# A change to a kernel

A Trainium2 kernel in raw Bass. Each change is traced through the code before it is run; then its result is given, and at the end why.

## The inputs

From the reference program:

~~~python
kernel_name = 'mk_vit_tower_postln_d1_tok_img256_r4_409163'
~~~

The reference program's inputs, by name, type and shape:

~~~text
x: float32 [8, 64, 128, 64]
L0_tok_W: float32 [64, 1152]
L0_ffn_router_w: float32 [8, 64]
L0_ffn_w1: float32 [8, 64, 64]
L0_ffn_b1: float32 [8, 64]
L0_ffn_w2: float32 [8, 64, 64]
L0_ffn_b2: float32 [8, 64]
~~~

## The kernel

This version passes the check below.

~~~python
import math
from contextlib import ExitStack
import numpy as np
import concourse.bass as bass
from concourse import mybir
F32 = mybir.dt.float32
F16 = mybir.dt.float16
BF16 = mybir.dt.bfloat16
ALU = mybir.AluOpType
ACT = mybir.ActivationFunctionType
AX = mybir.AxisListType
B, C, T, V = 8, 64, 128, 64
PATCH, STRIDE = 16, 8
NP = (T + STRIDE - PATCH) // STRIDE + 1
NM = T // STRIDE
NF = 2 * (PATCH // 2 + 1)
D = 64
E = 8
HALF = STRIDE // 2
BP = B // 2
NT = BP * NP
NTOK = 128 * NT
QC = 1024
NQ = NTOK // QC
PAIRS = NT // 2
START = (3, 8, 13)
EARLY = len(START)
LATE_SPLITS = {2: 5, 6: 6, 10: 7}
NS = NQ * NT
NC = NQ * PAIRS
SLOT_BANK = (0, 2, 6)
def slot_of(s):
    q = s // NT
    return (s - NT) % 3 if 0 < q < NQ - 1 else s % 2
def slot_before(s):
    for r in range(s - 1, -1, -1):
        if slot_of(r) == slot_of(s):
            return r
    return -1
NPAIR = E // 2
G = 8
NG = NT // G
CH = 4
NCH = G // CH
WIDE = NPAIR * 128 + E + D
XR = 3
XLEN = NM * HALF * V
CONSTS = 128 + HALF * NF + E + D + 2 * G
def constants():
    c = np.zeros((128, CONSTS + NPAIR * 128), np.float32)
    c[:, 0:128] = np.eye(128)
    for half in range(2):
        for s in range(HALF):
            for f in range(PATCH // 2 + 1):
                a = 2 * math.pi * f * (HALF * half + s) / PATCH
                c[64 * half:64 * half + 64, 128 + NF * s + f] = math.cos(a) / math.sqrt(PATCH)
                c[64 * half:64 * half + 64, 128 + NF * s + NF // 2 + f] = -math.sin(a) / math.sqrt(PATCH)
    at = 128 + HALF * NF
    c[:, at:at + E] = np.arange(E) - E
    at += E
    for row in range(128):
        c[row, at + row % 64] = 1.0
    at += D
    c[:, at:at + G] = -0.5
    c[:, at + G:at + 2 * G] = math.e
    for e in range(E):
        for part in range(2):
            c[part * E + e, CONSTS + 64 * e:CONSTS + 64 * e + 64] = 1.0
    return c
def tower(nc, x, W, router_w, w1, b1, w2, b2, consts, out):
    ctx = ExitStack()
    with ctx:
        def sb(name, shape, dt):
            return ctx.enter_context(nc.sbuf_tensor(name, shape, dt))
        def sem(name):
            return ctx.enter_context(nc.semaphore(name))
        cst = sb("cst", [128, CONSTS], F32)
        ident = cst[:, 0:128]
        dft = cst[:, 128:128 + HALF * NF].rearrange("p (s g) -> p s g", s=HALF)
        at = 128 + HALF * NF
        enum = cst[:, at:at + E]
        at += E
        both = cst[:, at:at + D]
        minus_half = cst[:, at + D:at + D + G]
        euler = cst[:, at + D + G:at + D + 2 * G]
        ident16 = sb("ident16", [128, 128], F16)
        sel = sb("sel", [2 * E, NPAIR * 128], F16)
        weff = sb("weff", [128, HALF, 128], F32)
        xedge = sb("xedge", [128, B, V], F32)
        ring = sb("ring", [128, XR * XLEN], F32)
        xring = ring[:, :].rearrange("p (r m s v) -> p r m s v", r=XR, m=NM, s=HALF)
        probs = ring[:, 0:4 * QC].rearrange("p (i q) -> p i q", i=4)
        probs_lo = ring[:, 4 * QC:6 * QC].bitcast(F16).rearrange("p (i q) -> p i q", i=4)
        sums = sb("sums", [128, B * (NM + 1) * V], F32)
        prod = sums[:, :].rearrange("p (b m c v) -> p b m c v", b=BP, m=NM + 1, c=2)
        outT = sums[:, 0:NTOK]
        wres = sums[:, (NQ - 1) * QC:(NQ - 1) * QC + 2 * WIDE].rearrange("p (i k) -> p i k", i=2)
        big = sb("big", [128, NTOK], F32)
        hilo, lohi = (big[:, i * NTOK // 2:(i + 1) * NTOK // 2].bitcast(F16) for i in range(2))
        h = sb("h", [128, NT, D], F32)
        f = sb("f", [128, NT, D], F32)
        wraw = f[0:D, 0:2 * NF, :].rearrange("o (g h) c -> o g h c", h=2)
        wdft = [h[:, NF * s:NF * s + NF, :] for s in range(3)] + [f[:, 2 * NF:3 * NF, :]]
        wpar = f[:, 3 * NF:3 * NF + 2 * HALF, :].rearrange("p (i s) o -> p i s o", i=2)
        fs = sb("fs", [128, NT, 2 * D], F16)
        sel_f = fs[0:2 * E, 0:2 * NPAIR * 128 // (2 * D), :].rearrange("p j o -> p (j o)").bitcast(F32)
        squares = sb("squares", [128, 2, G, D], F32)
        wpad = sb("wpad", [128, 128], F32)
        stat = sb("stat", [128, 8, NT], F32)
        rowsum = sb("rowsum", [128, NQ * NT], F32)
        rtmp = sb("rtmp", [128, 12, G * E], F32)
        rsmall = sb("rsmall", [128, 8, G], F32)
        wall = sb("wall", [128, WIDE], F32)
        wp = sb("wp", [128, 3, WIDE], BF16)
        w2s = sb("w2s", [128, NPAIR, D], F32)
        b1s = sb("b1s", [128, NPAIR], F32)
        hT = hilo
        combT = sb("combT", [2 * E, 2, G * 128], F16)
        late = ring[:, 0:15 * 512].rearrange("p (i t) -> p i t", t=512)
        hid, hidc, yT = late[:, 0:4], late[:, 4:8], late[:, 8:10]
        sq_o = late[:, 13, :].rearrange("p (j o) -> p j o", o=D)
        att, sq_g, sq_h = wall[:, 0:G * D].rearrange("p (j o) -> p j o", o=D), squares[:, 0], squares[:, 1]
        combine = late[:, 14, :].bitcast(F16)[:, 0:2 * G * 2 * E].rearrange("p (i j e) -> p i j e", i=2, e=2 * E)
        ps = ctx.enter_context(nc.psum_tensor("ps", [128, 4096], F32))
        def bank(i, n=1):
            return ps[:, 512 * i:512 * (i + n)]
        s_cst, s_self, s_wg, s_xe, s_w, s_w1r = (sem(n) for n in ("s_cst", "s_self", "s_wg", "s_xe", "s_w", "s_w1r"))
        s_xb = [sem(f"s_x{i}") for i in range(XR)]
        s_id16, s_zero, s_split, s_wp = (sem(n) for n in ("s_id16", "s_zero", "s_split", "s_wp"))
        s_wfold, s_weff, s_fold, s_sqf, s_wpad = (sem(n) for n in ("s_wfold", "s_weff", "s_fold", "s_sqf", "s_wpad"))
        s_prod, s_prodev, s_tr, s_h, s_pad, s_padev = (sem(n) for n in ("s_prod", "s_prodev", "s_tr", "s_h", "s_pad", "s_padev"))
        s_ss, s_rt, s_fs, s_ftr, s_ftev, s_ftev2 = (sem(n) for n in ("s_ss", "s_rt", "s_fs", "s_ftr", "s_ftev", "s_ftev2"))
        s_sc, s_pr, s_lo, s_ph, s_pv, s_oev = (sem(n) for n in ("s_sc", "s_pr", "s_lo", "s_ph", "s_pv", "s_oev"))
        (s_at, s_att, s_g, s_gsq, s_ss1, s_rn, s_gn, s_res, s_mean, s_cen, s_hsq, s_var, s_rstd, s_ln, s_hhi, s_hs,
         s_htr, s_htev, s_lg, s_gap, s_route, s_centred, s_exp, s_comb, s_ctr, s_cev, s_up, s_gelu, s_ex, s_hc, s_dn, s_yev, s_y, s_z,
         s_mean2, s_cen2, s_osq, s_var2, s_rstd2, s_fin, s_out) = (sem(n) for n in (
             "s_at", "s_att", "s_g", "s_gsq", "s_ss1", "s_rn", "s_gn", "s_res", "s_mean", "s_cen", "s_hsq", "s_var",
             "s_rstd", "s_ln", "s_hhi", "s_hs", "s_htr", "s_htev", "s_lg", "s_gap", "s_route", "s_centred", "s_exp", "s_comb", "s_ctr",
             "s_cev", "s_up", "s_gelu", "s_ex", "s_hc", "s_dn", "s_yev", "s_y", "s_z", "s_mean2", "s_cen2", "s_osq",
             "s_var2", "s_rstd2", "s_fin", "s_out"))
        s_ch = [sem(f"s_ch{i}") for i in range(2)]
        block = ctx.enter_context(nc.Block())
        def chained(eng, s, base=0):
            n = [0]
            def then(ins):
                n[0] += 1
                ins.then_inc(s, 1)
                eng.wait_ge(s, base + n[0])
            return then
        x_h = x.rearrange("b c (m h s) v -> b h c m (s v)", m=NM, h=2)
        out_t = out.rearrange("(bp b2) (v n) o -> bp b2 v n o", b2=2, n=NP)
        @block.sync
        def _(sp):
            for half in range(2):
                sp.dma_start(wraw[:, :, half, :], W.rearrange("o (g c) -> o g c", c=C)).then_inc(s_wg, 16)
            for b in range(B):
                for half in range(2):
                    if b >= XR:
                        sp.wait_ge(s_prod, b - XR + 1)
                    sp.dma_start(xring[64 * half:64 * half + 64, b % XR, :, :, :].rearrange("p m s v -> p m (s v)"),
                                 x_h[b, half]).then_inc(s_xb[b % XR], 16)
            for g in range(NG):
                sp.wait_ge(s_fin, g + 1)
                n0 = g * G % NP
                for b2 in range(2):
                    sp.dma_start(out_t[g * G // NP, b2, :, n0:n0 + G, :],
                                 h[64 * b2:64 * b2 + 64, g * G:(g + 1) * G, :]).then_inc(s_out, 16)
            sp.wait_ge(s_out, 16 * 2 * NG)
        @block.gpsimd
        def _(pool):
            pool.memset(wall[:, :], 0.0).then_inc(s_zero, 1)
            pool.wait_ge(s_zero, 1)
            for half in range(2):
                rows = slice(64 * half, 64 * half + 64)
                pool.dma_start(xedge[rows], x[:, :, T - 1, :].rearrange("b c v -> c b v")).then_inc(s_xe, 16)
                pool.dma_start(wall[rows, 0:512].rearrange("p (e k) -> p e k", e=E),
                               w1.rearrange("e d k -> d e k")).then_inc(s_w, 16)
                with nc.allow_non_contiguous_dma(reason="512 floats"):
                    pool.dma_start(wall[rows, 512:512 + E], router_w.rearrange("e d -> d e")).then_inc(s_w, 16)
                pool.dma_start(wall[half * E:half * E + E, 512 + E:], b2).then_inc(s_w, 16)
                pool.dma_start(w2s[rows], w2[half:E:2].rearrange("i k o -> k i o")).then_inc(s_w1r, 16)
                with nc.allow_non_contiguous_dma(reason="512 floats"):
                    pool.dma_start(b1s[rows], b1[half:E:2].rearrange("i k -> k i")).then_inc(s_w1r, 16)
            pool.wait_ge(s_cst, 16)
            nc.gpsimd.tensor_copy(ident16[:, :], ident).then_inc(s_id16, 1)
            pool.wait_ge(s_self, 16)
            nc.gpsimd.tensor_copy(sel[:, :], sel_f).then_inc(s_id16, 1)
            gt = nc.gpsimd.tensor_tensor
            def sl(n):
                return slice(n * G, n * G + G)
            for i in range(NG):
                pool.wait_ge(s_ss, i + 1)
                gt(stat[:, 2, sl(i)], stat[:, 1, sl(i)], minus_half, ALU.pow).then_inc(s_rt, 1)
            pool.wait_ge(s_w, 96)
            then = chained(pool, s_split)
            then(nc.gpsimd.tensor_copy(wp[:, 0, :], wall[:, :]))
            then(gt(wres[:, 0, :], wall[:, :], wp[:, 0, :], ALU.subtract))
            then(nc.gpsimd.tensor_copy(wp[:, 1, :], wres[:, 0, :]))
            then(gt(wres[:, 1, :], wres[:, 0, :], wp[:, 1, :], ALU.subtract))
            nc.gpsimd.tensor_copy(wp[:, 2, :], wres[:, 1, :]).then_inc(s_wp, 1)
            def wide(v):
                return v.unsqueeze(2).to_broadcast([128, G, D])
            def rsqrt(dst, src, n):
                return gt(stat[:, dst, sl(n)], stat[:, src, sl(n)], minus_half, ALU.pow)
            def exponential(q):
                pool.wait_ge(s_gap, q + 1)
                gt(rsmall[:, 3, :], euler, rsmall[:, 2, :], ALU.pow).then_inc(s_exp, 1)
            def centre(y):
                pool.wait_ge(s_mean, y + 1)
                gt(h[:, sl(y), :], h[:, sl(y), :], wide(stat[:, 2, sl(y)]), ALU.subtract).then_inc(s_cen, 1)
            def attention_scale(x):
                pool.wait_ge(s_ss1, x + 1)
                rsqrt(1, 0, x).then_inc(s_rn, 1)
            def residual(x):
                pool.wait_ge(s_gn, x + 1)
                gt(h[:, sl(x), :], h[:, sl(x), :], f[:, sl(x), :], ALU.add).then_inc(s_res, 1)
            def deviation(y):
                pool.wait_ge(s_var, y + 1)
                rsqrt(7, 3, y).then_inc(s_rstd, 1)
            def low_half(y):
                pool.wait_ge(s_hhi, y + 1)
                gt(fs[:, sl(y), D:2 * D], h[:, sl(y), :], fs[:, sl(y), 0:D], ALU.subtract).then_inc(s_hs, 1)
            for t in range(PAIRS):
                for i in range(EARLY):
                    at = t - START[i]
                    if at == 4:
                        attention_scale(i)
                        pool.wait_ge(s_rn, i + 1)
                        gt(f[:, sl(i), :], f[:, sl(i), :], wide(stat[:, 1, sl(i)]), ALU.mult).then_inc(s_gn, 1)
                        residual(i)
                    if at == 6 and i < EARLY - 1:
                        centre(i)
                    if at == 9 and i < EARLY - 1:
                        deviation(i)
                        pool.wait_ge(s_rstd, i + 1)
                        gt(h[:, sl(i), :], h[:, sl(i), :], wide(stat[:, 7, sl(i)]), ALU.mult).then_inc(s_ln, 1)
                    if at == 12 and i < EARLY - 1:
                        low_half(i)
                    if at == 19 and i == 0:
                        exponential(0)
            def elementwise(x, y, q, z):
                if y < NG:
                    centre(y)
                if z >= 1:
                    pool.wait_ge(s_var2, z)
                    rsqrt(7, 3, z - 1).then_inc(s_rstd2, 1)
                if x < NG:
                    attention_scale(x)
                if y < NG:
                    deviation(y)
                if q < NG:
                    exponential(q)
                if y < NG:
                    low_half(y)
                if x < NG:
                    residual(x)
                if z >= 1:
                    pool.wait_ge(s_rstd2, z)
                    gt(h[:, sl(z - 1), :], h[:, sl(z - 1), :], wide(stat[:, 7, sl(z - 1)]), ALU.mult).then_inc(s_fin, 1)
                if 0 <= z < NG:
                    pool.wait_ge(s_mean2, z + 1)
                    gt(h[:, sl(z), :], h[:, sl(z), :], wide(stat[:, 2, sl(z)]), ALU.subtract).then_inc(s_cen2, 1)
            for g in range(0, NG + 2):
                elementwise(g + 3, g + 2, g + 1, g - 1)
        @block.tensor
        def _(pe):
            mm = nc.tensor.matmul
            pe.wait_ge(s_cst, 16)
            pe.wait_ge(s_wg, 32)
            for g in range(NF):
                last = mm(ps[:, D * g:D * g + D], wraw[:, g, :, :].rearrange("o h c -> o (h c)"), ident[0:D, 0:D],
                          is_transpose=True, start=True, stop=True)
            last.then_inc(s_wfold, 1)
            pe.wait_ge(s_weff, 1)
            def products(b):
                pe.wait_ge(s_xb[b % XR], 32 * (b // XR + 1))
                if b >= 2:
                    pe.wait_ge(s_prodev, b - 1)
                for q in range(2):
                    for s in range(HALF):
                        last = mm(bank(2 * (b % 2) + q).rearrange("p (m v) -> p m v", v=V), weff[:, s, :],
                                  xring[:, b % XR, 8 * q:8 * q + 8, s, :], start=(s == 0), stop=(s == HALF - 1))
                last.then_inc(s_prod, 1)
            def tokens(i):
                bp, n0 = i // 2, 8 * (i % 2)
                pe.wait_ge(s_prodev, 2 * bp + 2)
                pe.wait_ge(s_padev, 1)
                if i >= 1:
                    pe.wait_ge(s_h, i)
                for k in range(8):
                    for s in range(2):
                        last = mm(bank(4 + s)[:, 64 * k:64 * k + 64],
                                  prod[64 * s:64 * s + 64, bp, n0 + k + s, :, :].rearrange("p c v -> p (c v)"),
                                  ident[64 * s:64 * s + 64, 64 * s:64 * s + 64], is_transpose=True, start=True, stop=True)
                last.then_inc(s_tr, 1)
            def split_transposes(i):
                pe.wait_ge(s_fs, i + 1)
                if i >= 1:
                    pe.wait_ge(s_ftev2, i)
                for k in range(8):
                    last = mm(bank(6).bitcast(F16)[:, 128 * k:128 * k + 128], fs[:, 8 * i + k, :], ident16[:, :],
                              is_transpose=True, start=True, stop=True)
                last.then_inc(s_ftr, 1)
                if i >= 1:
                    pe.wait_ge(s_ftev, i)
                for k in range(8):
                    for rows in (0, 64):
                        last = mm(bank(7).bitcast(F16)[rows:rows + 64, 128 * k:128 * k + 128],
                                  fs[:, 8 * i + k, 64 - rows:128 - rows], ident16[:, :], is_transpose=True,
                                  start=True, stop=True)
                last.then_inc(s_ftr, 1)
            for b in range(B):
                products(b)
                if b == 1:
                    pe.wait_ge(s_xe, 32)
                    pe.wait_ge(s_wpad, 1)
                    mm(bank(7).rearrange("p (b v) -> p b v", v=V), wpad[:, :], xedge[:, :, :],
                       start=True, stop=True).then_inc(s_pad, 1)
                if b >= 2:
                    tokens(b - 2)
                if b >= 4:
                    if b == 4:
                        pe.wait_ge(s_id16, 2)
                    split_transposes(b - 4)
            tokens(B - 2)
            split_transposes(4)
            tokens(B - 1)
            pe.wait_ge(s_prodev, B)
            def cross_scores(s):
                k, q0 = s % NT, s // NT * QC
                if slot_before(s) >= 0:
                    pe.wait_ge(s_pr, slot_before(s) + 1)
                for half in range(2):
                    mm(bank(SLOT_BANK[slot_of(s)] + half), hilo[:, 128 * k:128 * k + 128],
                       lohi[:, q0 + 512 * half:q0 + 512 * half + 512], start=True, stop=False, skip_group_check=True)
            def high_scores(s):
                k, q0 = s % NT, s // NT * QC
                for half, of in enumerate((hilo, lohi)):
                    rows = slice(64 * half, 64 * half + 64)
                    last = mm(bank(SLOT_BANK[slot_of(s)] + half), of[rows, 128 * k:128 * k + 128],
                              of[rows, q0 + 512 * half:q0 + 512 * half + 512], start=False, stop=True,
                              skip_group_check=True)
                last.then_inc(s_sc, 1)
            def weighted_high(c):
                pe.wait_ge(s_pr, 2 * c + 2)
                if c % PAIRS == 0 and c > 0:
                    pe.wait_ge(s_oev, c // PAIRS)
                for s in (2 * c, 2 * c + 1):
                    for half in range(2):
                        last = mm(bank(4 + half), fs[:, s % NT, :],
                                  probs[:, s % 4, :].bitcast(BF16)[:, 1024 * half + 1:1024 * half + 1024:2],
                                  start=(s % NT == 0), stop=False, skip_group_check=True)
                last.then_inc(s_ph, 1)
            def weighted_low(c):
                pe.wait_ge(s_lo, 2 * c + 2)
                for half in range(2):
                    for e in range(2):
                        s = 2 * c + e
                        last = mm(bank(4 + half)[64 * e:64 * e + 64, :], fs[:, s % NT, 0:64],
                                  probs_lo[:, s % 4, 512 * half:512 * half + 512],
                                  start=False, stop=(s % NT >= NT - 2), skip_group_check=True)
                last.then_inc(s_pv, 1)
            def attention_tokens(x, k0=0, k1=G):
                if x >= 1 and k0 == 0:
                    pe.wait_ge(s_att, x)
                for k in range(k0, k1):
                    last = mm(bank(6)[:, D * k:D * k + D], outT[:, 128 * (G * x + k):128 * (G * x + k) + 128], both,
                              start=True, stop=True)
                if k1 == G:
                    last.then_inc(s_at, 1)
            def token_transposes(y):
                pe.wait_ge(s_hs, y + 1)
                if y >= 1:
                    pe.wait_ge(s_centred, y)
                if y >= 2:
                    pe.wait_ge(s_cev, y - 1)
                for k in range(G):
                    last = mm(bank(7).bitcast(F16)[:, 128 * k:128 * k + 128], fs[:, G * y + k, :], ident16[:, :],
                              is_transpose=True, start=True, stop=True)
                last.then_inc(s_htr, 1)
            def router_logits(y):
                pe.wait_ge(s_wp, 1)
                pe.wait_ge(s_htev, y + 1)
                if y >= 1:
                    pe.wait_ge(s_cev, y)
                for k in range(G):
                    for part in range(3):
                        last = mm(bank(7)[:, E * k:E * k + E], hT[:, 128 * (G * y + k):128 * (G * y + k) + 128],
                                  wp[:, part, 512:512 + E], start=(part == 0), stop=(part == 2))
                last.then_inc(s_lg, 1)
            def combine_transposes(y):
                pe.wait_ge(s_comb, y + 1)
                pe.wait_ge(s_htev, min(y + 2, NG))
                for k in range(G):
                    last = mm(bank(7).bitcast(F16)[0:2 * E, 128 * k:128 * k + 128], combine[:, y % 2, k, :],
                              ident16[:, :], is_transpose=True, start=True, stop=True)
                last.then_inc(s_ctr, 1)
            def up(u):
                n, i = u // NPAIR, u % NPAIR
                if u >= 2:
                    pe.wait_ge(s_gelu, u - 1)
                for part in range(3):
                    last = mm(bank(u % 2), wp[:, part, 128 * i:128 * i + 128], hT[:, 512 * n:512 * n + 512],
                              start=(part == 0), stop=(part == 2))
                last.then_inc(s_up, 1)
            def beside(t):
                for i in range(EARLY):
                    at = t - START[i]
                    if at == -1:
                        attention_tokens(i)
                    if at == 12 and i == EARLY - 1:
                        attention_tokens(i + 1)
                    if at == 15 and i < EARLY - 1:
                        token_transposes(i)
                    if at == 17 and i == 0:
                        router_logits(i)
                    if at == 25 and i == 0:
                        combine_transposes(i)
                if t == PAIRS - 1:
                    pe.wait_ge(s_pr, NQ * NT - 1)
                    up(0)
                    up(1)
            for c in range(NC + 2):
                q, t = c // PAIRS, c % PAIRS
                boundary = c >= 2 and c < NC and t == 1
                if q == NQ - 1 and t >= 1 or c == NC:
                    if c == NC - PAIRS + 1:
                        pe.wait_ge(s_pr, NS - NT)
                    beside(c - 1 - (NQ - 1) * PAIRS)
                if 1 <= c < PAIRS and t - 1 in LATE_SPLITS:
                    split_transposes(LATE_SPLITS[t - 1])
                if c == 1:
                    pe.wait_ge(s_h, NG)
                if c < PAIRS and t % 4 == 0:
                    pe.wait_ge(s_ftev, t // 4 + 1)
                    pe.wait_ge(s_ftev2, t // 4 + 1)
                if boundary:
                    weighted_low(c - 2)
                if c < NC:
                    for s in (2 * c, 2 * c + 1):
                        cross_scores(s)
                    for s in (2 * c, 2 * c + 1):
                        high_scores(s)
                if c >= 2 and not boundary:
                    weighted_low(c - 2)
                if 1 <= c <= NC:
                    weighted_high(c - 1)
            pe.wait_ge(s_w1r, 64)
            def expand(u):
                n, i = u // NPAIR, u % NPAIR
                pe.wait_ge(s_cev, n // NCH + 1)
                if u >= 2:
                    pe.wait_ge(s_hc, u - 1)
                t0 = 512 * (n % NCH)
                mm(bank(2 + u % 2), sel[:, 128 * i:128 * i + 128], combT[:, n // NCH % 2, t0:t0 + 512],
                   start=True, stop=True).then_inc(s_ex, 1)
            def down(u):
                n, i = u // NPAIR, u % NPAIR
                if u == 0:
                    pe.wait_ge(s_oev, NQ)
                if i == 0 and n >= 1:
                    pe.wait_ge(s_yev, n)
                pe.wait_ge(s_hc, u + 2)
                for e in range(2):
                    last = mm(bank(4)[64 * e:64 * e + 64, :], w2s[:, i + e, :], hidc[:, (u + e) % 4, :],
                              start=(i == 0), stop=False, skip_group_check=True)
                if i == 2:
                    t0 = 512 * (n % NCH)
                    for part in range(3):
                        e = part % 2
                        last = mm(bank(4)[64 * e:64 * e + 64, :], wp[0:2 * E, part, 512 + E:],
                                  combT[:, n // NCH % 2, t0:t0 + 512], start=False, stop=(part > 0),
                                  skip_group_check=True)
                last.then_inc(s_dn, 1)
            def result(n):
                pe.wait_ge(s_yev, n + 1)
                if n >= 1:
                    pe.wait_ge(s_z, n)
                for k in range(CH):
                    last = mm(bank(5)[:, 128 * k:128 * k + 128], yT[:, n % 2, 128 * k:128 * k + 128], ident,
                              is_transpose=True, start=True, stop=True)
                last.then_inc(s_y, 1)
            for g in range(NG + 1):
                for s in range(8):
                    u = 8 * g + s
                    if 2 <= u < 8 * NG:
                        up(u)
                    if 1 <= u <= 8 * NG:
                        expand(u - 1)
                    if u >= 4 and u % 2 == 0 and u - 4 < 8 * NG:
                        down(u - 4)
                    if u >= 7 and u % 4 == 3 and (u - 7) // 4 < 2 * NG:
                        result((u - 7) // 4)
                    if s >= 4 and g + 4 < NG:
                        attention_tokens(g + 4, 2 * s - 8, 2 * s - 6)
                    if s == 7 and 0 <= g + 2 < NG:
                        token_transposes(g + 2)
                    if s == 0 and 1 <= g < NG:
                        combine_transposes(g)
                    if s == 1 and g + 1 < NG:
                        router_logits(g + 1)
        @block.scalar
        def _(act):
            a = nc.scalar.activation
            act.dma_start(cst[:, :], consts[:, 0:CONSTS]).then_inc(s_cst, 16)
            act.dma_start(sel_f, consts[0:2 * E, CONSTS:]).then_inc(s_self, 16)
            def h_squares(i):
                act.wait_ge(s_h, i + 1)
                if i >= 2:
                    act.wait_ge(s_ss, i - 1)
                a(squares[:, i % 2], h[:, G * i:G * i + G, :], ACT.Square).then_inc(s_sqf, 1)
            def split_out(i):
                act.wait_ge(s_ftr, 2 * i + 2)
                a(lohi[:, 1024 * i:1024 * i + 1024], bank(7).bitcast(F16), ACT.Copy).then_inc(s_ftev, 1)
            for b in range(B):
                act.wait_ge(s_prod, b + 1)
                a(prod[:, b // 2, 0:NM, b % 2, :], bank(2 * (b % 2), 2).rearrange("p (m v) -> p m v", v=V),
                  ACT.Copy).then_inc(s_prodev, 1)
                if b == 1:
                    act.wait_ge(s_pad, 1)
                    a(prod[:, :, NM, :, :], bank(7).rearrange("p (b c v) -> p b c v", c=2, v=V),
                      ACT.Copy).then_inc(s_padev, 1)
                if b >= 2:
                    h_squares(b - 2)
                if b >= 4:
                    split_out(b - 4)
            h_squares(B - 2)
            split_out(4)
            h_squares(B - 1)
            def sl(n):
                return slice(n * G, n * G + G)
            def attended_squared(x):
                act.wait_ge(s_g, x + 1)
                a(sq_g, f[:, sl(x), :], ACT.Square).then_inc(s_gsq, 1)
            def centred_squared(y):
                act.wait_ge(s_cen, y + 1)
                a(sq_h, h[:, sl(y), :], ACT.Square).then_inc(s_hsq, 1)
            def high_half(y):
                act.wait_ge(s_ln, y + 1)
                a(fs[:, sl(y), 0:D], h[:, sl(y), :], ACT.Copy).then_inc(s_hhi, 1)
            def transposed_out(y):
                act.wait_ge(s_htr, y + 1)
                a(hT[:, 1024 * y:1024 * y + 1024], bank(7).bitcast(F16), ACT.Copy).then_inc(s_htev, 1)
            def combine_out(g):
                act.wait_ge(s_ctr, g + 1)
                if g >= 2:
                    act.wait_ge(s_y, 2 * g - 2)
                a(combT[:, g % 2, :], bank(7).bitcast(F16)[0:2 * E, :], ACT.Copy).then_inc(s_cev, 1)
            def beside(t):
                for i in range(EARLY):
                    at = t - START[i]
                    if at == 25 and i == 0:
                        combine_out(i)
                    if at == 2:
                        attended_squared(i)
                    if at == 8 and i < EARLY - 1:
                        centred_squared(i)
                    if at == 12 and i < EARLY - 1:
                        high_half(i)
                    if at == 15 and i < EARLY - 1:
                        transposed_out(i)
            for s in range(NS):
                q, k = s // NT, s % NT
                if q == 0 and k % 2 == 0 and k // 2 - 1 in LATE_SPLITS:
                    split_out(LATE_SPLITS[k // 2 - 1])
                act.wait_ge(s_sc, s + 1)
                if s >= 4:
                    act.wait_ge(s_ph, s // 2 - 1)
                    act.wait_ge(s_lo, s - 3)
                a(probs[:, s % 4, :], bank(SLOT_BANK[slot_of(s)], 2), ACT.Exp,
                  accum_out=rowsum[:, s:s + 1]).then_inc(s_pr, 1)
                if q == NQ - 1 and k % 2:
                    beside(k // 2)
            act.wait_ge(s_w1r, 64)
            act.wait_ge(s_pv, NQ * PAIRS - 1)
            for g in range(NG + 2):
                for s in range(8):
                    u, x, y, z = 8 * g + s, g + 3, g + 2, g - 1
                    if u < 8 * NG:
                        act.wait_ge(s_up, u + 1)
                        if u >= 4:
                            act.wait_ge(s_hc, u - 3)
                        a(hid[:, u % 4, :], bank(u % 2), ACT.Gelu, bias=b1s[:, u % 4:u % 4 + 1]).then_inc(s_gelu, 1)
                    if s == 0 and 1 <= g < NG:
                        combine_out(g)
                    if u >= 6 and u % 4 == 2 and (u - 6) // 4 < 2 * NG:
                        n = (u - 6) // 4
                        act.wait_ge(s_dn, 2 * n + 2)
                        if n >= 2:
                            act.wait_ge(s_y, n - 1)
                        a(yT[:, n % 2, :], bank(4), ACT.Copy).then_inc(s_yev, 1)
                    if s == 1 and x < NG:
                        attended_squared(x)
                    if s == 1 and y < NG:
                        centred_squared(y)
                    if s == 5 and y < NG:
                        high_half(y)
                    if s == 7 and y < NG:
                        transposed_out(y)
                    if s == 0 and 0 <= z - 1 < NG:
                        act.wait_ge(s_cen2, z)
                        a(sq_o, h[:, sl(z - 1), :], ACT.Square).then_inc(s_osq, 1)
        @block.vector
        def _(dve):
            tt, ts, cp, red = nc.vector.tensor_tensor, nc.vector.tensor_scalar, nc.vector.tensor_copy, nc.vector.tensor_reduce
            stt = nc.vector.scalar_tensor_tensor
            def wide(v, n, d=D):
                return v.unsqueeze(2).to_broadcast([128, n, d])
            dve.wait_ge(s_wfold, 1)
            raw = ps[:, 0:NF * D].rearrange("p (g o) -> p g o", o=D)
            for s in range(HALF):
                tt(wdft[s], raw, wide(dft[:, s, :], NF), ALU.mult).then_inc(s_fold, 1)
            for s in range(HALF):
                dve.wait_ge(s_fold, s + 1)
                by_f = wdft[s].rearrange("p (r f) o -> p o r f", r=2)
                for odd in range(2):
                    last = red(wpar[:, odd, s, :], by_f[:, :, :, odd::2], AX.XY, ALU.add)
            last.then_inc(s_fold, 1)
            dve.wait_ge(s_fold, HALF + 1)
            tt(weff[:, :, 0:D], wpar[:, 0], wpar[:, 1], ALU.add)
            tt(weff[:, :, D:2 * D], wpar[:, 0], wpar[:, 1], ALU.subtract).then_inc(s_weff, 1)
            dve.wait_ge(s_weff, 1)
            red(wpad[:, :], weff[:, :, :].rearrange("p s k -> p k s"), AX.X, ALU.add).then_inc(s_wpad, 1)
            then = chained(dve, s_ch[0])
            def tokens_out(i):
                dve.wait_ge(s_tr, i + 1)
                red(h[:, 8 * i:8 * i + 8, :], bank(4, 2).rearrange("p (s n o) -> p n o s", s=2, o=D),
                    AX.X, ALU.add).then_inc(s_h, 1)
            def norms(i):
                sl = slice(G * i, G * i + G)
                dve.wait_ge(s_sqf, i + 1)
                then(red(stat[:, 0, sl], squares[:, i % 2], AX.X, ALU.add))
                ts(stat[:, 1, sl], stat[:, 0, sl], 1e-24, None, ALU.max).then_inc(s_ss, 1)
            def normed(i):
                sl = slice(G * i, G * i + G)
                dve.wait_ge(s_rt, i + 1)
                then(tt(f[:, sl, :], h[:, sl, :], wide(stat[:, 2, sl], G), ALU.mult))
                then(cp(fs[:, sl, 0:D], f[:, sl, :]))
                tt(fs[:, sl, D:2 * D], f[:, sl, :], fs[:, sl, 0:D], ALU.subtract).then_inc(s_fs, 1)
            def splits_out(i):
                dve.wait_ge(s_ftr, 2 * i + 1)
                cp(hilo[:, 1024 * i:1024 * i + 1024], bank(6).bitcast(F16)).then_inc(s_ftev2, 1)
            for b in range(2, B):
                tokens_out(b - 2)
                if b >= 4:
                    splits_out(b - 4)
                norms(b - 2)
                normed(b - 2)
            tokens_out(B - 2)
            splits_out(4)
            norms(B - 2)
            tokens_out(B - 1)
            normed(B - 2)
            norms(B - 1)
            normed(B - 1)
            def low_part(s):
                dve.wait_ge(s_pr, s + 1)
                if s >= 4:
                    dve.wait_ge(s_pv, s // 2 - 1)
                tt(probs_lo[:, s % 4, :], probs[:, s % 4, :], probs[:, s % 4, :].bitcast(BF16)[:, 1:2 * QC:2],
                   ALU.subtract).then_inc(s_lo, 1)
            def sums_out(q):
                dve.wait_ge(s_pv, (q + 1) * PAIRS)
                cp(outT[:, q * QC:q * QC + QC], bank(4, 2)).then_inc(s_oev, 1)
            then = chained(dve, s_ch[1])
            def shares(n0, n1):
                t = slice(n0 * G, n1 * G)
                then(red(stat[:, 4, t], rowsum[:, :].rearrange("p (q k) -> p k q", q=NQ)[:, t, :], AX.X, ALU.add))
                then(nc.vector.reciprocal(stat[:, 5, t], stat[:, 4, t]))
                then(ts(stat[:, 6, t], stat[:, 5, t], 1.0 - 0.8, None, ALU.mult))
            def sl(n):
                return slice(n * G, n * G + G)
            def attended(x):
                dve.wait_ge(s_at, x + 1)
                tt(att, bank(6).rearrange("p (j o) -> p j o", o=D), wide(stat[:, 6, sl(x)], G),
                   ALU.mult).then_inc(s_att, 1)
                dve.wait_ge(s_att, x + 1)
                stt(f[:, sl(x), :], f[:, sl(x), :], 0.8, att, ALU.mult, ALU.add).then_inc(s_g, 1)
            def attended_squares(x):
                dve.wait_ge(s_gsq, x + 1)
                then(red(stat[:, 5, sl(x)], sq_g, AX.X, ALU.add))
                ts(stat[:, 0, sl(x)], stat[:, 5, sl(x)], 1e-24, None, ALU.max).then_inc(s_ss1, 1)
            def attended_normed(x):
                dve.wait_ge(s_rn, x + 1)
                tt(f[:, sl(x), :], f[:, sl(x), :], wide(stat[:, 1, sl(x)], G), ALU.mult).then_inc(s_gn, 1)
            def mean(n, ready, done):
                dve.wait_ge(*ready)
                then(red(stat[:, 5, sl(n)], h[:, sl(n), :], AX.X, ALU.add))
                ts(stat[:, 2, sl(n)], stat[:, 5, sl(n)], 1.0 / D, None, ALU.mult).then_inc(done, 1)
            def variance(n, squares, ready, done):
                dve.wait_ge(*ready)
                then(red(stat[:, 5, sl(n)], squares, AX.X, ALU.add))
                ts(stat[:, 3, sl(n)], stat[:, 5, sl(n)], 1.0 / D, 1e-5, ALU.mult, ALU.add).then_inc(done, 1)
            def scaled(n, ready, done):
                dve.wait_ge(*ready)
                tt(h[:, sl(n), :], h[:, sl(n), :], wide(stat[:, 7, sl(n)], G), ALU.mult).then_inc(done, 1)
            def by_tile(v):
                return v.rearrange("p (t e) -> p t e", e=E)
            def R(i):
                return by_tile(rtmp[:, i, :])
            def of_tile(i):
                return wide(rsmall[:, i, :], G, E)
            numbers = enum.unsqueeze(1).to_broadcast([128, G, E])
            STEPS = 14
            ORDER = (0, 1, 2, 3, 4, 5, 6, 8, 7, 9, 10, 11, 12, 13)
            NEEDS = {1: 0, 2: 1, 3: 2, 4: 3, 5: 4, 6: 5, 7: 6, 9: 8, 10: 7, 11: 10, 12: 11, 13: 12, 14: 13}
            def logits_out(y):
                dve.wait_ge(s_lg, y + 1)
                logits = by_tile(bank(7)[:, 0:G * E])
                then(red(rsmall[:, 0, :], logits, AX.X, ALU.max))
                tt(R(0), logits, of_tile(0), ALU.subtract).then_inc(s_centred, 1)
            def route(y, step):
                if step in NEEDS:
                    dve.wait_ge(s_route, STEPS * y + ORDER.index(NEEDS[step]) + 1)
                else:
                    dve.wait_ge(s_centred, y + 1)
                if step == 0:
                    stt(R(2), R(0), 0.0, numbers, ALU.is_equal, ALU.mult).then_inc(s_route, 1)
                if step == 1:
                    red(rsmall[:, 1, :], R(2), AX.X, ALU.min).then_inc(s_route, 1)
                if step == 2:
                    tt(R(3), numbers, of_tile(1), ALU.is_equal).then_inc(s_route, 1)
                if step == 3:
                    stt(R(4), R(3), -1e30, R(0), ALU.mult, ALU.add).then_inc(s_route, 1)
                if step == 4:
                    red(rsmall[:, 2, :], R(4), AX.X, ALU.max).then_inc(s_gap, 1)
                    dve.wait_ge(s_gap, y + 1)
                    tt(R(5), R(4), of_tile(2), ALU.is_equal).then_inc(s_route, 1)
                if step == 5:
                    tt(R(6), R(5), numbers, ALU.mult).then_inc(s_route, 1)
                if step == 6:
                    red(rsmall[:, 4, :], R(6), AX.X, ALU.min).then_inc(s_route, 1)
                if step == 7:
                    tt(R(7), numbers, of_tile(4), ALU.is_equal).then_inc(s_route, 1)
                if step == 8:
                    dve.wait_ge(s_exp, y + 1)
                    ts(rsmall[:, 5, :], rsmall[:, 3, :], 1.0, None, ALU.add).then_inc(s_route, 1)
                if step == 9:
                    nc.vector.reciprocal(rsmall[:, 6, :], rsmall[:, 5, :]).then_inc(s_route, 1)
                if step == 10:
                    tt(R(8), R(7), of_tile(3), ALU.mult).then_inc(s_route, 1)
                if step == 11:
                    tt(R(9), R(8), R(3), ALU.add).then_inc(s_route, 1)
                if step == 12:
                    tt(R(10), R(9), of_tile(6), ALU.mult).then_inc(s_route, 1)
                if step == 13:
                    if y >= 2:
                        dve.wait_ge(s_ctr, y - 1)
                    cp(combine[:, y % 2, :, 0:E], R(10)).then_inc(s_route, 1)
                if step == 14:
                    tt(combine[:, y % 2, :, E:2 * E], R(10), combine[:, y % 2, :, 0:E], ALU.subtract).then_inc(s_comb, 1)
            def weigh(u):
                dve.wait_ge(s_gelu, u + 1)
                dve.wait_ge(s_ex, u + 1)
                if u >= 4:
                    dve.wait_ge(s_dn, u // 2 - 1)
                tt(hidc[:, u % 4, :], hid[:, u % 4, :], bank(2 + u % 2), ALU.mult).then_inc(s_hc, 1)
            def residual(n):
                dve.wait_ge(s_y, n + 1)
                t = slice(CH * n, CH * n + CH)
                y = bank(5).rearrange("p (j s o) -> p j s o", s=2, o=D)
                then(stt(h[:, t, :], h[:, t, :], 2.0, y[:, :, 0, :], ALU.mult, ALU.add))
                tt(h[:, t, :], h[:, t, :], y[:, :, 1, :], ALU.add).then_inc(s_z, 1)
            STEPS_OF = {1: ((), (), (0,)), 2: ((), (1,), (2,)), 3: ((), (3,), ()), 4: ((), (4,), (5,)),
                        5: ((), (6,), (8, 7)), 6: ((9, 10), (11,), ()), 7: ((), (12,), (13,))}
            def beside(t):
                for i in range(EARLY):
                    at = t - START[i]
                    if at == 0:
                        shares(i, i + 1)
                        attended(i)
                    if at == 13 and i == EARLY - 1:
                        shares(EARLY, EARLY + 1)
                        attended(EARLY)
                    if at == 3:
                        attended_squares(i)
                    if at == 6:
                        mean(i, (s_res, i + 1), s_mean)
                    if at == 9 and i < EARLY - 1:
                        variance(i, sq_h, (s_hsq, i + 1), s_var)
                    if at >= 17 and i == 0:
                        if at == 17:
                            logits_out(i)
                        for step in (ORDER + (STEPS,))[max(0, 3 * (at - 18)):max(0, 3 * (at - 18) + 3)]:
                            route(i, step)
            for s in range(NS):
                q, k = s // NT, s % NT
                if q == 0 and k % 2 == 0 and k // 2 - 1 in LATE_SPLITS:
                    splits_out(LATE_SPLITS[k // 2 - 1])
                if s == NS - NT:
                    dve.wait_ge(s_wp, 1)
                if q > 0 and k == 0:
                    sums_out(q - 1)
                low_part(s)
                if q == NQ - 1 and k % 2:
                    beside(k // 2)
            sums_out(NQ - 1)
            for g in range(NG + 3):
                for s in range(8):
                    u, x, y, q, z = 8 * g + s, g + 3, g + 2, g + 1, g - 1
                    steps = STEPS_OF.get(s, ((),) * 3) if 0 <= q < NG else ((),) * 3
                    for step in steps[0]:
                        route(q, step)
                    if 1 <= u <= 8 * NG:
                        weigh(u - 1)
                    if s == 1 and 0 <= q < NG:
                        logits_out(q)
                    if s == 0 and 1 <= g < NG:
                        route(g, STEPS)
                    for step in steps[1]:
                        route(q, step)
                    if u >= 8 and u % 4 == 0 and (u - 8) // 4 < 2 * NG:
                        residual((u - 8) // 4)
                    if s == 0 and EARLY < x < NG:
                        attended(x)
                    if s == 3 and x == EARLY:
                        shares(EARLY + 1, NG)
                    if s == 0 and 1 <= z <= NG:
                        variance(z - 1, sq_o, (s_osq, z), s_var2)
                    if s == 2 and x < NG:
                        attended_squares(x)
                    if s == 2 and 0 <= y < NG:
                        variance(y, sq_h, (s_hsq, y + 1), s_var)
                    if s == 4 and x < NG:
                        attended_normed(x)
                    if s == 4 and 0 <= y < NG:
                        scaled(y, (s_rstd, y + 1), s_ln)
                    if s == 7 and x < NG:
                        mean(x, (s_res, x + 1), s_mean)
                    if s == 5 and 0 <= z < NG:
                        mean(z, (s_z, 2 * z + 2), s_mean2)
                    for step in steps[2]:
                        route(q, step)
_INS = ["x", "L0_tok_W", "L0_ffn_router_w", "L0_ffn_w1", "L0_ffn_b1", "L0_ffn_w2", "L0_ffn_b2"]
def kernel(**inputs):
    import numpy as _np
    import concourse.bacc as _bacc
    from concourse import mybir as _mybir
    from concourse.bass_utils import run_bass_kernel_spmd as _run
    nc = _bacc.Bacc("TRN2", target_bir_lowering=False, num_devices=1)
    arrays, args = {}, []
    for name in _INS:
        a = _np.ascontiguousarray(inputs[name])
        arrays[f"in_{name}_dram"] = a
        args.append(nc.dram_tensor(f"in_{name}_dram", a.shape, _mybir.dt.from_np(a.dtype), kind="ExternalInput").ap())
    c = constants()
    arrays["consts_dram"] = c
    args.append(nc.dram_tensor("consts_dram", c.shape, _mybir.dt.from_np(c.dtype), kind="ExternalInput").ap())
    args.append(nc.dram_tensor("out_dram", (B, V * NP, D), _mybir.dt.float32, kind="ExternalOutput").ap())
    tower(nc, *args)
    r = _run(nc, [arrays], core_ids=[0])
    return r.results[0]["out_dram"]
~~~

## The check

Each version is built for the chip and then run in the instruction-level simulator with its race detector on. The run must end, and the outputs must be finite and agree with the reference within bounds. A version can fail by a data race, a semaphore race, a deadlock, NaN or inf, wrong values, a read of memory that it has not written, or a refusal by the build. The simulator fills memory that was never written with NaN and refuses most reads of bytes that still belong to an earlier tile. The race detector takes semaphore waits and drains, with what follows from them, as order. Queue order serves between TensorE's matmuls and transposes, except in the row-tile case below; on another engine it does not order a compute instruction's write after an earlier compute instruction's read, whatever the distance. It also counts as data races, when nothing orders them, two engines on one PSUM bank and 32-partition quadrant, reads included; two matmuls from different row tiles of one tiling mode into one bank and quadrant; and two Pool instructions in which different Q7 cores both read or both write the same 16 partitions, the cores being counted from each operand's start partition. A wait on an engine's compute instruction covers its earlier compute instructions. Most reads of SBUF or PSUM bytes last written under another tensor's name are refused, padding included.

## Change 1, to the kernel above

~~~diff
--- before.py
+++ after.py
@@ -90,7 +90,7 @@
         ring = sb("ring", [128, XR * XLEN], F32)
         xring = ring[:, :].rearrange("p (r m s v) -> p r m s v", r=XR, m=NM, s=HALF)
         probs = ring[:, 0:4 * QC].rearrange("p (i q) -> p i q", i=4)
-        probs_lo = ring[:, 4 * QC:6 * QC].bitcast(F16).rearrange("p (i q) -> p i q", i=4)
+        probs_lo = ring[:, 4 * QC:8 * QC].bitcast(F16).rearrange("p (i q) -> p i q", i=8)
         sums = sb("sums", [128, B * (NM + 1) * V], F32)
         prod = sums[:, :].rearrange("p (b m c v) -> p b m c v", b=BP, m=NM + 1, c=2)
         outT = sums[:, 0:NTOK]
@@ -120,7 +120,7 @@
         hid, hidc, yT = late[:, 0:4], late[:, 4:8], late[:, 8:10]
         sq_o = late[:, 13, :].rearrange("p (j o) -> p j o", o=D)
         att, sq_g, sq_h = wall[:, 0:G * D].rearrange("p (j o) -> p j o", o=D), squares[:, 0], squares[:, 1]
-        combine = late[:, 14, :].bitcast(F16)[:, 0:2 * G * 2 * E].rearrange("p (i j e) -> p i j e", i=2, e=2 * E)
+        combine = ring[:, 8 * QC:8 * QC + 512].bitcast(F16)[:, 0:2 * G * 2 * E].rearrange("p (i j e) -> p i j e", i=2, e=2 * E)
         ps = ctx.enter_context(nc.psum_tensor("ps", [128, 4096], F32))
         def bank(i, n=1):
             return ps[:, 512 * i:512 * (i + n)]
@@ -335,12 +335,26 @@
                        lohi[:, q0 + 512 * half:q0 + 512 * half + 512], start=True, stop=False, skip_group_check=True)
             def high_scores(s):
                 k, q0 = s % NT, s // NT * QC
-                for half, of in enumerate((hilo, lohi)):
-                    rows = slice(64 * half, 64 * half + 64)
-                    last = mm(bank(SLOT_BANK[slot_of(s)] + half), of[rows, 128 * k:128 * k + 128],
-                              of[rows, q0 + 512 * half:q0 + 512 * half + 512], start=False, stop=True,
-                              skip_group_check=True)
+                for m in (0, 64):
+                    for half, of in enumerate((hilo, lohi)):
+                        rows = slice(64 * half, 64 * half + 64)
+                        last = mm(bank(SLOT_BANK[slot_of(s)] + half)[m:m + 64, :],
+                                  of[rows, 128 * k + m:128 * k + m + 64],
+                                  of[rows, q0 + 512 * half:q0 + 512 * half + 512], start=False, stop=True,
+                                  skip_group_check=True)
                 last.then_inc(s_sc, 1)
+            def weighted_low_rows(c, swapped):
+                if not swapped:
+                    pe.wait_ge(s_lo, 2 * c + 2)
+                for e in range(2):
+                    s = 2 * c + e
+                    for r in range(2):
+                        rows, half = slice(64 * r, 64 * r + 64), 1 - r if swapped else r
+                        last = mm(bank(4 + half)[64 * e:64 * e + 64, :], fs[rows, s % NT, 0:64],
+                                  probs_lo[rows, s % 8, 512 * half:512 * half + 512],
+                                  start=False, stop=(s % NT >= NT - 2), skip_group_check=True)
+                if swapped and c % 2 == 1:
+                    last.then_inc(s_pv, 1)
             def weighted_high(c):
                 pe.wait_ge(s_pr, 2 * c + 2)
                 if c % PAIRS == 0 and c > 0:
@@ -357,9 +371,10 @@
                     for e in range(2):
                         s = 2 * c + e
                         last = mm(bank(4 + half)[64 * e:64 * e + 64, :], fs[:, s % NT, 0:64],
-                                  probs_lo[:, s % 4, 512 * half:512 * half + 512],
+                                  probs_lo[:, s % 8, 512 * half:512 * half + 512],
                                   start=False, stop=(s % NT >= NT - 2), skip_group_check=True)
-                last.then_inc(s_pv, 1)
+                if c % 2 == 1:
+                    last.then_inc(s_pv, 1)
             def attention_tokens(x, k0=0, k1=G):
                 if x >= 1 and k0 == 0:
                     pe.wait_ge(s_att, x)
@@ -422,7 +437,9 @@
                     up(1)
             for c in range(NC + 2):
                 q, t = c // PAIRS, c % PAIRS
-                boundary = c >= 2 and c < NC and t == 1
+                boundary = c >= 2 and t == 1
+                rows_of = (c - 3) // 2 if c % 2 else (c - 4) // 2
+                low_rows = rows_of >= 0 and 2 * rows_of % PAIRS != PAIRS - 2
                 if q == NQ - 1 and t >= 1 or c == NC:
                     if c == NC - PAIRS + 1:
                         pe.wait_ge(s_pr, NS - NT)
@@ -435,14 +452,16 @@
                     pe.wait_ge(s_ftev, t // 4 + 1)
                     pe.wait_ge(s_ftev2, t // 4 + 1)
                 if boundary:
+                    weighted_low(c - 3)
                     weighted_low(c - 2)
                 if c < NC:
                     for s in (2 * c, 2 * c + 1):
                         cross_scores(s)
-                    for s in (2 * c, 2 * c + 1):
-                        high_scores(s)
-                if c >= 2 and not boundary:
-                    weighted_low(c - 2)
+                for e in range(2):
+                    if c < NC:
+                        high_scores(2 * c + e)
+                    if low_rows:
+                        weighted_low_rows(2 * rows_of + e, c % 2 == 0)
                 if 1 <= c <= NC:
                     weighted_high(c - 1)
             pe.wait_ge(s_w1r, 64)
@@ -572,7 +591,8 @@
                 if q == NQ - 1 and k % 2:
                     beside(k // 2)
             act.wait_ge(s_w1r, 64)
-            act.wait_ge(s_pv, NQ * PAIRS - 1)
+            act.wait_ge(s_ph, NC - 1)
+            act.wait_ge(s_lo, NS - 2)
             for g in range(NG + 2):
                 for s in range(8):
                     u, x, y, z = 8 * g + s, g + 3, g + 2, g - 1
@@ -655,12 +675,12 @@
             normed(B - 1)
             def low_part(s):
                 dve.wait_ge(s_pr, s + 1)
-                if s >= 4:
-                    dve.wait_ge(s_pv, s // 2 - 1)
-                tt(probs_lo[:, s % 4, :], probs[:, s % 4, :], probs[:, s % 4, :].bitcast(BF16)[:, 1:2 * QC:2],
+                if s >= 8:
+                    dve.wait_ge(s_pv, (s // 2 - 4) // 2 + 1)
+                tt(probs_lo[:, s % 8, :], probs[:, s % 4, :], probs[:, s % 4, :].bitcast(BF16)[:, 1:2 * QC:2],
                    ALU.subtract).then_inc(s_lo, 1)
             def sums_out(q):
-                dve.wait_ge(s_pv, (q + 1) * PAIRS)
+                dve.wait_ge(s_pv, (q + 1) * PAIRS // 2)
                 cp(outT[:, q * QC:q * QC + QC], bank(4, 2)).then_inc(s_oev, 1)
             then = chained(dve, s_ch[1])
             def shares(n0, n1):
~~~

### Trace

**Step 1. Inventory, in diff order.** Sizes: T=128 gives NP=16, NM=16, NT=64, QC=1024, NQ=8, PAIRS=32, NS=512, NC=256, NG=8, XLEN=4096, ring = 12288 floats.
- `probs_lo`: 4 slots become 8, ring floats 4096–8191.
- `combine`: moves from ring 7168 to ring 8192–8703.
- `high_scores`: each matmul is split into two 64-column tiles.
- `weighted_low_rows`: new; 64-row tiles into banks 4/5, may increment `s_pv`.
- `weighted_low`: `s % 8`, `s_pv` only for odd c.
- PE loop: `boundary`, `rows_of`, `low_rows`, two low calls at a boundary, interleaving.
- ACT tail: the `s_pv` wait becomes `s_ph` ≥ 255 and `s_lo` ≥ 510.
- DVE: `low_part` and `sums_out` have new `s_pv` counts.

**Step 2. Ring layout.** 4096 floats bitcast to F16 are 8192 elements, 8×1024, so the shape fits. Slot j covers 4096+512j. `combine` takes 256 of 1024 F16 elements, inside the ring. Same tensor name, and route steps 13 and 14 write both halves before `combine_transposes` reads after `s_comb`. The x DMAs and `products` reads there ended long before: `low_part` waits `s_pr`, which follows the PE product stream, itself behind `s_xb`.

**Step 3. Late aliases.** hid = 0–2047 (probs slots 0,1), hidc = 2048–4095 (probs 2,3), yT = 4096–5119 (probs_lo 0,1), sq_o = 6656–7167, which is now probs_lo slot 5. Is sq_o written too soon? Its ACT write waits `s_cen2`, which follows `s_mean2`, a DVE instruction after `sums_out(7)`, which waited for the last `s_pv`. The yT write waits `s_dn`, on PE after all low matmuls. Both are ordered.

**Step 4. ACT tail.** hid overwrites probs of s=508,509. Readers: `weighted_high(254)`, the 255th `s_ph`, and `low_part(508)`, `low_part(509)`, the 510th `s_lo`. The new waits name exactly these. The removed `s_pv` wait might also have guarded fs: `high_half(2)` at g=0 writes fs tiles 16–23, whose low reads (c=232..235) ended by iteration 238, before `s_ph` 255. Later y come after `s_up` waits on matmuls issued after all lows. hidc is written by DVE after `sums_out(7)`.

**Step 5. Which pair runs when.** For odd c, `rows_of=(c-3)//2`: c=3 runs chunks 0,1 unswapped; c=4 runs 0,1 swapped; c=5 and 6 run 2,3. c=0,1,2 give a negative value. c=32 gives 14, chunks 28,29 swapped. c=33 and 34 give 15, and 30%32 equals PAIRS-2, so they are skipped; instead the boundary at c=33 runs `weighted_low(30)` and `(31)`. Last trips: c=256 gives 126, chunks 252,253 swapped; c=257 has t=1, so the boundary runs 254 and 255. c=1 is excluded by `c >= 2`. Every chunk is done once.

**Step 6. Values.** Unswapped: rows 0–63 into bank 4, 64–127 into bank 5. Swapped: `half = 1 - r` gives the other combinations. Each half receives all 128 rows of K, into partitions 64e as before. `high_scores` uses columns 128k+m for output partitions m..m+63, covering both halves after `cross_scores` started the bank. The bank 4/5 start stays in `weighted_high`: chunk 0 at c=1, before c=3; chunk 32 at c=33, after the boundary lows and `s_oev` ≥ 1.

**Step 7. `s_pv` counts.** One increment per pair, in order: swapped for odd chunk, or `weighted_low` for odd c. `sums_out(0)` waits 16, the increment of `weighted_low(31)`; `sums_out(7)` waits 128, of chunk 255. `low_part(8)` waits (4-4)//2+1 = 1, pair 0, which read slots 0–3. s=12 waits 2. s=68 waits 16, and its slot 4 was last read by chunk 30, in pair 15. s=511 waits (255-4)//2+1=126, pair 125 (chunks 250,251), whose slots 4–7 are those reused. The overwrite is covered.

**Step 8. Can the delayed release deadlock?** For chunk c even, `low_part(2c)` waits for PE iteration c itself. That iteration's unblocked requirements are `s_pr` of earlier scores; in two-slot blocks `cross_scores(2c+1)` needs `s_pr` ≥ 2c, ACT s=2c-1 needs `s_lo` ≥ 2c-4. No dependence returns to `low_part(2c)`; the swapped call has no wait. At odd c the wait is `s_lo` ≥ 2(c-2)+2, as before.
Boundary 33: DVE finishes `low_part(63)`, which needs `s_pv` 14 (iteration 30), then blocks in `sums_out(0)`. PE iteration 33 needs `s_lo` ≥ 64, available, and gives `s_pv` 16 before its own `cross_scores`. `weighted_high(32)` then gets `s_oev`. No cycle.
Last block: DVE `attended(0)` after `low_part(455)` (t=3) needs `attention_tokens(0)` at c=227, ahead of that iteration's lows; `low_part(455)` needs 112, delivered at c=225. `logits_out(0)` at t=20 needs PE c=245's beside call; c=244 is swapped and waits on no `s_lo`. Closed.

**Step 9. fs and hilo overwritten in the last block.** ACT `high_half(0)` at t=15 writes tiles 0–7, read by low chunks 224–227, finished by c=230. ACT then holds `s_sc` for s=479, from c=239, and a wait covers earlier PE instructions. `high_half(1)` at t=20 touches chunks 228–231, finished by c=234. Ordered.

**Step 10. Row tiles on one bank: a PSUM conflict?** Inside an iteration r=0 and r=1 go to different banks, and both e values keep that mapping. `high_scores` sends rows 0–63 to even banks 0,2,6 and rows 64–127 to odd ones, never 4/5. Across iterations the mapping flips: c=3 puts rows 0–63 into bank 4, c=4 puts rows 64–127 there. No semaphore covers the c=3 lows with e=1. Between them stand `weighted_high(2)`, a full 128-row matmul into both banks, and the full-row `cross_scores`. The check orders TensorE by queue except across row tiles of one mode, and a full-row matmul is another mode occupying every row group. The chain row tile, full, other row tile is therefore ordered. The Trainium skill also states that matmuls start and complete in program order, with different row tiles of one tiling mode as the hazard. `weighted_high` runs for every c from 1 to 256, so every flip is separated; the boundary lows use all 128 rows.

**Step 11. Operand legality.** Tiles are 64×64 at starts 0/64, with lhsT and rhs on the same partitions and 512 fp32 outputs in one bank. These match the tile-position rule in the Trainium skill's TensorE page. F16 operands are unchanged.

**Step 12. Weighing.** No fault followed from the lines. The riskiest access is the flipped row tile into bank 4 or 5; the line that closes it is `weighted_high(c - 1)` between consecutive low groups. Residual doubt is how the detector treats that full-row separator. The forecast is a pass.

Verdict before the run: it passes the check (chance of passing: 80 in 100).

### Result

The version failed with a data race.

~~~text
PsumBankConflict: PSUM bank conflict (core 0): PE WRITE(ps) and the earlier PE WRITE(ps) both use PSUM bank 5, partitions 0-31, and nothing orders them: the earlier instruction is PE instruction #417 and engine PE is only synchronized with PE instructions through #415. PSUM collision: two Tensor Engine matmuls from different row tiles (stationary operands at SBUF partitions 64 and 0, tiling mode 64x64) write the same PSUM bank quadrant (partitions 0-63 and 0-63) without ordering. The PE array runs different row tiles of one tiling mode concurrently; on trn2 this is NRT error 1004 (PSUM_COLLISION) at 4 or more fp32 columns per matmul and silently wrong sums at 1-2 columns.
Prior Instruction I-796 :  PE Matmult out=[dt.float32@ps_set+2560:[[4096, 64], [1, 512]]] in=[dt.float16@ring_set+1583616:[[24576, 64], [1, 512]], dt.float16@fs_set+524544:[[8192, 64], [1, 64]]] start_tensor_calc=False stop_tensor_calc=False tile_size=(64, 64) tile_position=(64, 0) 
Current Instruction I-816 :  PE Matmult out=[dt.float32@ps_set+2560:[[4096, 64], [1, 512]]] in=[dt.float16@ring_set+8704:[[24576, 64], [1, 512]], dt.float16@fs_set:[[8192, 64], [1, 64]]] start_tensor_calc=False stop_tensor_calc=False tile_size=(64, 64) tile_position=(0, 0) 
Prior Instruction Traceback:
  File
~~~

## Trying a fix

Operand offsets identify I-796 as `weighted_low_rows(1, False)` at c=3: s=2, rows 64-127, bank 5. I-816 is `weighted_low_rows(0, True)` at c=4: s=0, rows 0-63, the same bank. `half = 1 - r if swapped else r` flips the row tile each iteration. Full-row `weighted_high` between them supplies no semaphore order. Before I-816, `cross_scores(9)` waits `s_pr` ≥ 8, reaching only `high_scores(7)`, likely #415; the interleaved `for e in range(2)` loop issues the prior low after it. In three-slot blocks the matching wait reaches only the first score of the previous iteration. A repair needs every low row tile under an already waited score. Issuing both low calls between `cross_scores` and both `high_scores` does that without new waits.

~~~diff
--- before.py
+++ after.py
@@ -458,9 +458,10 @@
                     for s in (2 * c, 2 * c + 1):
                         cross_scores(s)
-                for e in range(2):
-                    if c < NC:
-                        high_scores(2 * c + e)
-                    if low_rows:
+                if low_rows:
+                    for e in range(2):
                         weighted_low_rows(2 * rows_of + e, c % 2 == 0)
+                if c < NC:
+                    for s in (2 * c, 2 * c + 1):
+                        high_scores(s)
                 if 1 <= c <= NC:
                     weighted_high(c - 1)
~~~

The next iteration's second `cross_scores` waits for at least the exponential of s=2c, whose `s_sc` now follows all lows of iteration c. Slot changes at s=64 and s=448 keep this; at c=256 `beside(31)` waits `s_pr` ≥ 511. The new risk is deadlock, since `s_lo` ≥ 2c-2 is awaited before `high_scores(2c)`, but `low_part(2c-3)` needs only earlier scores and releases. Counts and slots stay unchanged. A hidden second fault remains the main doubt. Chance of passing: 88 in 100.

The patched version passed the check.

The pass confirms that low calls placed ahead of both `high_scores` are covered by waits already present; the patched version was not run on a chip. The patch cures the fault and gives up the interleaving of `high_scores` with the low row tiles. "A repair needs every low row tile under an already waited score" is too strong: a semaphore on each low group's last matmul, awaited in `weighted_low_rows`, would also do.

## Why change 1 failed

The check decides the case: queue order between TensorE instructions does not serve across row tiles, and full-row matmuls in between do not restore it. Before the change `weighted_low` used all 128 rows, so banks 4 and 5 saw no differing row tiles in that phase. Whether a chip would meet the collision across the full-row matmuls in between is unclear: the Trainium skill's PSUM page reports the error for different row tiles of one tiling mode on one bank and quadrant and leaves their synchronization to software, while its TensorE page says that matmuls complete in program order.

The trace in hindsight. Step 10 went wrong. It found the right flip and saw that no semaphore covers the last lows of c=3, then concluded: "The chain row tile, full, other row tile is therefore ordered." That assumed queue order can be chained through a matmul of another tiling mode, which neither the check nor the run grants. Listing what each iteration waits for before its lows, and what the previous iteration issued after the score so covered, would have ended the question. Step 12 named the same separator as the closing line and so repeated the error. The counts in steps 5, 7 and 8 hold on recount; the patched version leaves them unchanged.

To carry over. When a change splits a matmul into row tiles and lets different row tiles of one tiling mode write one PSUM bank and quadrant in turn, look for a semaphore wait or a drain that covers the last matmul of the earlier row tile at every flip. Full-row matmuls in between do not count as order for this check. A wait on a later compute instruction of the same engine covers it too, so issue order can decide.
